# A change to a kernel

A Trainium2 kernel in raw Bass. Each change is traced through the code before it is run; then its result is given, and at the end why.

## The inputs

From the reference program:

~~~python
kernel_name = 'mk_gnn_preln_d1_gnn_r8_af5081'
_drawn_inputs = setup_inputs
def setup_inputs(seed: int=0):
    np.random.seed(seed)
    _w = jnp.asarray
    def _rec_inputs():
        import jax
        import jax.numpy as jnp
        _gk = jax.random.key(seed)
        x = -0.000202 + 1 * jax.random.normal(jax.random.fold_in(_gk, 1), (12500, 128), jnp.float32)
        src = jax.random.randint(jax.random.fold_in(_gk, 2), (200000,), 0, 12500, jnp.int32)
        dst = jax.random.randint(jax.random.fold_in(_gk, 3), (200000,), 0, 12500, jnp.int32)
        _o = jnp.argsort(dst, stable=True)
        src = src[_o]
        dst = dst[_o]
        return (x, src, dst)
    x, src, dst = _rec_inputs()
    def _L0_gnn_setup():
        import jax, jax.numpy as jnp
        import numpy as np
        N, E, F, H, L = (6250, 75000, 128, 128, 5)
        key = jax.random.key(seed)
        ks = jax.random.split(key, 16)
        s = 1.0 / np.sqrt(H)
        u = lambda k, shape: jax.random.uniform(k, shape, jnp.float32, -s, s)
        return {'x': jax.random.normal(ks[0], (N, F), jnp.float32), 'edge_index': jax.random.randint(ks[1], (2, E), 0, N, jnp.int64), 'enc_w1': u(ks[2], (H, F)), 'enc_b1': u(ks[3], (H,)), 'enc_w2': u(ks[4], (H, H)), 'enc_b2': u(ks[5], (H,)), 'conv_w': u(ks[6], (L, H, H)), 'gru_wih': u(ks[7], (3 * H, H)), 'gru_whh': u(ks[8], (3 * H, H)), 'gru_bih': u(ks[9], (3 * H,)), 'gru_bhh': u(ks[10], (3 * H,)), 'dec_w1': u(ks[11], (H, H)), 'dec_b1': u(ks[12], (H,)), 'dec_w2': u(ks[13], (F, H)), 'dec_b2': u(ks[14], (F,))}
    _L0_gnn_all = _L0_gnn_setup()
    _L0_gnn_in = {k: v for k, v in _L0_gnn_all.items() if k in ('enc_w1', 'enc_b1', 'enc_w2', 'enc_b2', 'conv_w', 'gru_wih', 'gru_whh', 'gru_bih', 'gru_bhh', 'dec_w1', 'dec_b1', 'dec_w2', 'dec_b2')}
    del _L0_gnn_all
    return {'x': x, 'src': src, 'dst': dst, 'L0_gnn_enc_w1': _L0_gnn_in['enc_w1'], 'L0_gnn_enc_b1': _L0_gnn_in['enc_b1'], 'L0_gnn_enc_w2': _L0_gnn_in['enc_w2'], 'L0_gnn_enc_b2': _L0_gnn_in['enc_b2'], 'L0_gnn_conv_w': _L0_gnn_in['conv_w'], 'L0_gnn_gru_wih': _L0_gnn_in['gru_wih'], 'L0_gnn_gru_whh': _L0_gnn_in['gru_whh'], 'L0_gnn_gru_bih': _L0_gnn_in['gru_bih'], 'L0_gnn_gru_bhh': _L0_gnn_in['gru_bhh'], 'L0_gnn_dec_w1': _L0_gnn_in['dec_w1'], 'L0_gnn_dec_b1': _L0_gnn_in['dec_b1'], 'L0_gnn_dec_w2': _L0_gnn_in['dec_w2'], 'L0_gnn_dec_b2': _L0_gnn_in['dec_b2']}
def setup_inputs(seed=0):
    import zlib
    import numpy as np
    out = dict(_drawn_inputs(seed))
    spreads = {}
    factors = {'L0_gnn_enc_w1': 3.444,
     'L0_gnn_enc_b1': 5.835,
     'L0_gnn_enc_w2': 3.867,
     'L0_gnn_enc_b2': 9.198,
     'L0_gnn_conv_w': 4.2,
     'L0_gnn_gru_wih': 2.715,
     'L0_gnn_gru_whh': 21.298,
     'L0_gnn_gru_bih': 200.0,
     'L0_gnn_gru_bhh': 200.0,
     'L0_gnn_dec_b1': 8.0,
     'L0_gnn_dec_b2': 4.985}
    for name, (base, spread) in spreads.items():
        noise = np.random.default_rng([zlib.crc32(name.encode()), seed]).standard_normal(out[name].shape)
        drawn = base * np.exp(spread * noise) if base else spread * noise
        out[name] = jnp.asarray(drawn.astype(out[name].dtype))
    for name, factor in factors.items():
        out[name] = (out[name] * factor).astype(out[name].dtype)
    return out
~~~

## The kernel

This version passes the check below. Parts that the changes do not touch are left out, as marked.

~~~python
from contextlib import ExitStack
import concourse.bass as bass
from concourse import mybir
P = 128
F32 = mybir.dt.float32
F32R = mybir.dt.float32r
BF16 = mybir.dt.bfloat16
FP16 = mybir.dt.float16
U8 = mybir.dt.uint8
U16 = mybir.dt.uint16
I16 = mybir.dt.int16
I32 = mybir.dt.int32
ALU = mybir.AluOpType
ACT = mybir.ActivationFunctionType
AX_X = mybir.AxisListType.X
N_NODES = 12500
N_EDGES = 200000
LAYERS = 5
H = 128
EPS = 1e-5
X_PARTS = 4
CHUNK = 512
J = CHUNK // P
CHUNKS = -(-N_NODES // CHUNK)
LAST = CHUNKS - 1
LAST_J = -(-(N_NODES - LAST * CHUNK) // P)
NODES_PAD = LAST * CHUNK + LAST_J * P
BLOCKS = NODES_PAD // P
TILES = -(-N_EDGES // P)
GT = 8
GROUPS = -(-TILES // GT)
GROUP_NODES = NODES_PAD // GROUPS
TILE_NODES = GROUP_NODES // GT
MARGIN = 64
ROWS = P
SHIFTS = 2 * MARGIN
PLACE = 2 * H
STEPS = CHUNK // GROUP_NODES
ITER_TILES = STEPS * GT
TAIL_GROUPS = GROUPS - LAST * STEPS
SLOTS = 4
TILE_COLS = CHUNKS * ITER_TILES
GROUP_COLS = CHUNKS * STEPS
SUM_COLS = CHUNK - MARGIN + SHIFTS + ROWS
DENSE_CHUNKS = 14
FIRST_DENSE = 12
PIECE = 7
PIECES = BLOCKS // PIECE
UNITS = ((0, 4), (4, 7))
STRIP_UNITS = PIECES * len(UNITS)
RING_UNITS = 2 * len(UNITS)
PORTIONS = PIECES // 2
PORTION = 2 * PIECE
AHEAD, FRONT, LIGHT = 6, 12, 7
FIRST_BUILT, FIRST_STRIP, FIRST_PORTION = 6, 9, 0
SUB = 4
SUBS = DENSE_CHUNKS * CHUNK // SUB
SET = 4
SET_NODES = SET * SUB
CHUNK_SETS = CHUNK // SET_NODES
SETS = DENSE_CHUNKS * CHUNK_SETS
EIGHTH = 64
EIGHTHS = CHUNK // EIGHTH
HALF = EIGHTH // 2
EIGHTH_SETS = EIGHTH // SET_NODES
ALL_EIGHTHS = DENSE_CHUNKS * EIGHTHS
ROW = PIECE * EIGHTH
# ... lines 68 to 74 stand in the diff
WIN_ROWS = N_EDGES // GRAIN + 8
FIRST_COLS = -(-TILE_COLS // P)
KEY_TILES = 3 * DENSE_CHUNKS
KEY_BANKS = -(-KEY_TILES // J)
def cuts(n, parts):
    return [(n * i + parts - 1) // parts for i in range(parts + 1)]
X_AT = cuts(LAST, X_PARTS)
assert GROUP_NODES * GROUPS == NODES_PAD and GROUPS % SLOTS == 0 and STEPS == 2 * SLOTS and TAIL_GROUPS == SLOTS
assert PLACE + ROWS + ROWS // 2 <= CHUNK and 2 * (SUM_COLS - CHUNK) <= CHUNK
assert MARGIN <= GROUP_NODES and TILE_NODES * GT == GROUP_NODES and FIRST_DENSE < DENSE_CHUNKS
assert PIECE * PIECES == BLOCKS and PIECES % 2 == 0 and KEYS <= SET_COLS and KEYS < 2048 and 2 * DENSE_CHUNKS % J == 0
assert LAST % (2 * X_PARTS) == 0 and ALL_EIGHTHS % 2 == 0 and SET == 4
W_FOLD, W_HH, W_ENC1, W_ENC2, W_DEC1, W_DEC2 = 0, 3, 7, 8, 10, 11
W_CONV = (9, 6, 12, 13, 14)
W_BLOCKS = 15
W_LATER = 7
B_ENC1, B_ENC2, B_IH, B_HH, B_DEC1 = 0, 1, 2, 5, 8
B_COLS = 9
R, Z, N = 0, 1, 2
DUMP_ROWS = P
G_STEPS = 11
N_LOADS = 4
N_EDGE_LOADS = 4
N_CONSTS = 13
N_FLAGS = 5
def tiles_of(c, s):
    return min(GT, TILES - (c * STEPS + s) * GT) if isinstance(c, int) else GT
def in_turn(a, b):
    n = len(a) + len(b)
    both = [(len(a) and (2 * i + 1) * n / len(a), True, x) for i, x in enumerate(a)]
    both += [(len(b) and (2 * i + 1) * n / len(b), False, x) for i, x in enumerate(b)]
    return [(first, x) for _, first, x in sorted(both)]
def in_stages(*stages, between=None):
    for number in range(CHUNKS + len(stages) - 1):
        for s in reversed(range(len(stages))):
            chunk = number - s
            if stages[s] and 0 <= chunk <= LAST:
                stages[s](chunk, LAST_J if chunk == LAST else J)
        if between:
            between(number)
def wait(engine, semaphore, value):
    if not isinstance(value, int) or value > 0:
        engine.wait_ge(semaphore, value)
class Stage:
    def __init__(self, layer):
        self.layer = layer
        self.first = layer == 0
        self.dense = FIRST_DENSE if self.first else DENSE_CHUNKS
        self.c0 = self.dense
        self.gathered_chunks = LAST - self.dense
        self.steps = GROUPS - self.dense * STEPS
        self.n_pieces = self.dense * PIECES
        self.end = self.steps - LIGHT
        first, end = (self.c0 - 1, STEPS - 1), (LAST, TAIL_GROUPS - 1)
        self.groups = [divmod(g, STEPS) for g in range(first[0] * STEPS + first[1], end[0] * STEPS + end[1] + 1)]
        self.halves = 2 * (end[0] + 1) - (2 * first[0] + first[1] // SLOTS)
        self.staged = end[0] + 1 - first[0]
        self.moves = LAST - self.c0
        self.old_loads = (CHUNKS, 0) if self.first else (self.dense + 1, self.gathered_chunks)
        earlier = [Stage(n) for n in range(layer)]
        self.v = layer * CHUNKS
        self.group = sum(len(e.groups) for e in earlier) - (first[0] * STEPS + first[1])
        self.half = sum(e.halves for e in earlier) - (2 * first[0] + first[1] // SLOTS)
        self.iteration = sum(e.staged for e in earlier) - first[0]
        self.moved = sum(e.moves for e in earlier)
        self.move0 = self.moved - self.c0
        self.carry0 = self.iteration + first[0] - layer - self.c0 + 1
        self.strips = sum(e.dense for e in earlier)
        self.old = [sum(e.old_loads[i] for e in earlier) for i in range(2)]
        self.tiles_before = [sum(tiles_of(c, s) for e in earlier for c, s in e.groups if s % SLOTS == slot) for slot in range(SLOTS)]
        self.spread_gru()
    def sets_to(self, step):
        if step < FIRST_BUILT:
            return -(-CHUNK_SETS * (step + 1) // FIRST_BUILT)
        return min(SETS, CHUNK_SETS - (CHUNK_SETS - SETS) * (step + 1 - FIRST_BUILT) // (self.end - FIRST_BUILT))
    def units_to(self, step):
        all_units = self.dense * STRIP_UNITS
        return max(0, min(all_units, -(-all_units * (step + 1 - FIRST_STRIP) // (self.end - FIRST_STRIP))))
    def widened_to(self, step):
        if step < FIRST_STRIP - 1:
            return 0
        return min(self.dense * STRIP_UNITS, self.units_to(step) + len(UNITS))
# ... lines 157 to 163 left out
        before = AHEAD if step < 0 else self.pieces_to(step - 1)
# ... lines 165 to 167 left out
    def spread_gru(self):
        ready = [(self.strip_end(i) + 2, i) for i in range(self.dense)]
        ready += [((d + 1) * STEPS + (2 if d < self.gathered_chunks - 1 else 1), self.dense + d) for d in range(self.gathered_chunks)]
# ... lines 171 to 174 left out
        for i in range(self.dense - 1):
            assert self.gru_at[i] + 1 <= self.strip_end(i + 1)
        assert self.gru_at[LAST - 1] + 3 == self.gru_at[LAST] == self.steps
# ... lines 178 to 180 left out
        if not isinstance(c, int):
            at = self.c0 + 1
            return c * (2 * 16 * GT) + (self.gathered(at, s) - at * 2 * 16 * GT)
        slot = s % SLOTS
        return 16 * (self.tiles_before[slot] + sum(tiles_of(*g) for g in self.groups if g <= (c, s) and g[1] % SLOTS == slot))
    def bank_of(self, i):
        return i % 2 if 0 < self.layer < LAYERS - 1 else 0
    def bank_free(self, i):
        if i == 0:
            return self.strips - (self.layer > 1)
        return self.strips + i - (0 < self.layer < LAYERS - 1)
    def agg_bank(self, s):
        return 0 if self.first else s % 2
    def number_of(self, chunk):
        return self.order.index(chunk)
    def late_portions(self):
        return list(range((self.dense - 2) * J // PORTION, (self.dense * J - 1) // PORTION + 1))
    def piece(self, i, p):
        if not self.first and isinstance(i, int) and i == 0:
            late = Stage(self.layer - 1).late_portions() + [PORTIONS - 1]
            order = [portion for portion in range(PORTIONS) if portion not in late] + late
            return 2 * order[p // 2] + p % 2
        return p
    def unit(self, i, p, u):
        return (i + self.strips) * STRIP_UNITS + (p * len(UNITS) + u)
    def pieces_loaded(self, i, p):
        return (i + self.strips) * (16 * PIECES // 2) + 16 * (p // 2 + 1)
    def old_loaded(self, d, kind):
        return d * 16 + 16 * (self.old[kind] + 1)
def gnn(nc, x, src, dst, dst_next, firsts, group_firsts, dst_rows, windows, weights, biases, dec_b2, out):
    table = [nc.dram_tensor(f"table{i}", (NODES_PAD, 2 * H), F32, kind="Internal").ap() for i in range(2)]
    folded = nc.dram_tensor("folded", (LAYERS, P, 3 * H), F32, kind="Internal").ap()
    states = nc.dram_tensor("states", (CHUNKS, P, CHUNK), F32, kind="Internal").ap()
    adjacency = nc.dram_tensor("adjacency", (DENSE_CHUNKS, P, PIECES, EIGHTHS * ROW), U8, kind="Internal").ap()
    keys = nc.dram_tensor("keys", (P, 3 * SUBS), F32, kind="Internal").ap()
    sums = nc.dram_tensor("sums", (NODES_PAD + DUMP_ROWS, H), F32, kind="Internal").ap()
    def chunk_rows(rows, c, j):
        if j == J:
            return rows[0:LAST * CHUNK, :].rearrange("(c j p) f -> c p j f", p=P, j=J)[c, :, :, :]
        return rows[LAST * CHUNK:NODES_PAD, :].rearrange("(j p) f -> p j f", p=P)
    def by_tile(tile, j, f=H):
        return tile[:, 0:j * f].rearrange("p (j f) -> p j f", f=f)
    ctx = ExitStack()
    with ctx:
        def sb(name, shape, dt=F32):
            return ctx.enter_context(nc.sbuf_tensor(name, shape, dt))
        def ps(name):
            return ctx.enter_context(nc.psum_tensor(name, [P, CHUNK], F32))
        def sem(name):
            return ctx.enter_context(nc.semaphore(name))
        w = sb("w", [P, W_BLOCKS * H])
        b = sb("b", [P, B_COLS])
        b_rz = sb("b_rz", [P, 2])
        b2_all = sb("b2_all", [P, H])
        ones_all = sb("ones_all", [P, P])
        ones_bf = sb("ones_bf", [P, 1], BF16)
        identity = sb("identity", [P, P])
        src_all = sb("src_all", [P, TILE_COLS], I16)
        dst_rel = sb("dst_rel", [P, TILE_COLS], BF16)
        numbers = sb("numbers", [P, ROWS], BF16)
        starts = sb("starts", [P, GROUP_COLS], I32)
        flags = sb("flags", [P, N_FLAGS])
        n_outside = sb("n_outside", [1, 1], I32)
        src_stage = sb("src_stage", [P, ITER_TILES], I32)
        dst_stage = sb("dst_stage", [P, ITER_TILES])
        rows = sb("rows", [P, H])
        running = sb("running", [P, SUM_COLS])
        chunk_sum = sb("chunk_sum", [P, CHUNK])
        strip_sum = sb("strip_sum", [P, CHUNK])
        h_old = [sb("h_old0", [P, CHUNK]), sb("h_old1", [P, CHUNK])]
        gate_r = sb("gate_r", [P, CHUNK])
        gate_z = sb("gate_z", [P, CHUNK])
        gate_n = sb("gate_n", [P, CHUNK])
        diff = sb("diff", [P, CHUNK])
        h_new = sb("h_new", [P, CHUNK])
        pre_n = gate_r
        table_stage = sb("table_stage", [P, J * 2 * H])
        by_half = table_stage[:, :].bitcast(F32R).rearrange("p (j i f) -> p j i f", i=2, f=H)
        first_states = [h_new, chunk_sum]
        relu_h, decT = gate_n, diff
# ... lines 261 to 266 stand in the diff
        parts = sb("parts", [P, BLOCKS, 2, H], F32R)
        counts = sb("counts", [P, 2, PIECE, CHUNK], F32R)
        raw = sb("raw", [P, 2, EIGHTHS, ROW], U8)
        messages = sb("messages", [P, SLOTS, GT, 2, H], F32R)
        selection = sb("selection", [P, 2, GT, ROWS], F32R)
        taken = [0]
        def carve(elements, dt=F32, size=4):
            at = taken[0]
            taken[0] += (elements * size + 3) // 4
            assert taken[0] <= ROOM
            piece = room[:, at:taken[0]]
            return piece if dt is F32 else piece.bitcast(dt)
        first_room = carve(NODES_PAD + DUMP_ROWS)
        x_rows = first_room[:, 0:NODES_PAD]
        zeros = first_room
        dst_f = carve(TILE_COLS)
        stats = carve(BLOCKS * 6).rearrange("p (k s) -> p k s", s=6)
        mean, rstd, ln_a, ln_b = (carve(BLOCKS) for _ in range(4))
        first_i = carve(FIRST_COLS, I32)
        first_f = carve(FIRST_COLS)
        limit_i = carve(DENSE_CHUNKS, I32)
        limit = carve(DENSE_CHUNKS)
        tile_f = carve(DENSE_CHUNKS)
        tile_i = carve(DENSE_CHUNKS, I32)
        start_f = carve(DENSE_CHUNKS)
        start_i = carve(DENSE_CHUNKS, I32)
        grain_i = carve(DENSE_CHUNKS, I32)
        b2_row = carve(H)[0:1, :]
        lower = carve(P)
        dump_i = carve(1, I32)
        dump = carve(1)
        tile_src = carve(1, I32)
        tile_dst = carve(1)
        tile_row = carve(1)
        tile_dup = carve(1)
        tile_index = carve(1, I32)
        tile_diag, tile_equal, tile_before, tile_messages, tile_sums = (carve(P) for _ in range(5))
        tile_halves = carve(2 * H)
        sum_rows = carve(CHUNK)
        cols_i = carve(ROWS, I32)
        group_firsts_i = carve(GROUP_COLS, I32)
        group_first = carve(GROUP_COLS)
        bases_i = carve(GROUP_COLS, I32)
        assert taken[0] <= BUILD_ROOM
        taken[0] = BUILD_ROOM
        edge_keys = carve(3 * SUBS)
        first_stages = [table_stage[:, :], carve(J * 2 * H)]
        assert taken[0] <= BLOCKS * 2 * H
        taken[0] = BLOCKS * 2 * H
        second = taken[0] + PIECE * CHUNK
        eighth_words = BLOCKS * EIGHTH // 4
        eighth_counts = room[:, second:second + 2 * eighth_words].bitcast(U16).rearrange("p (u k d) -> p u k d", u=2, d=HALF)
        eighth_rows = room[:, second:second + 2 * eighth_words].bitcast(U8).rearrange("p (u n e) -> p u n e", u=2, n=PIECES)
        keys_at = second + 2 * eighth_words
        chunk_keys = [room[:, keys_at:keys_at + 3 * KEY_SETS], h_old[1][:, 0:3 * KEY_SETS]]
# ... lines 322 to 333 stand in the diff
        dst_next_all = dst_next_all_room[:, 0:TILE_COLS]
        t_key = dst_next_all_room[:, 0:SUBS].bitcast(F32)
        limits_i = carve(SUBS, I32)
        t_in = limits_i.bitcast(F32)
        dst_i_room = carve(max(TILE_COLS, SUBS), I32)
        dst_i = dst_i_room[:, 0:TILE_COLS]
        src_i = carve(TILE_COLS, I32)
        limits = carve(SUBS)
        falls = limits[:, 0:TILE_COLS]
        before_limit = [carve(SUBS, BF16, 2) for _ in range(2)]
        tile_dsts = carve(SUBS, I32)
        edges = carve(2 * SUBS, I32)
        fold_stage = edges[:, 0:LAYERS * 3 * H].bitcast(F32).rearrange("p (l e) -> p l e", l=LAYERS)
        t_u = dst_i_room[:, 0:SUBS].bitcast(F32)
        t_high, t_weight = limits, t_in
        def by_sub(values):
            return values.rearrange("p (k e) -> p k e", e=P)
        first_halves = [stage.bitcast(F32R).rearrange("p (j i f) -> p j i f", i=2, f=H) for stage in first_stages]
        edges_of = edges.rearrange("p (k i e) -> p k i e", i=2, e=P)
        agg0_ps, strip_bank = ps("agg_ps"), ps("strip_ps")
        strip_ps = strip_bank[:, :]
        r_ps, z_ps = ps("r_ps"), ps("z_ps")
        four_ps = ctx.enter_context(nc.psum_tensor("four_ps", [P, 4 * CHUNK], F32))
        spare_ps, hn_ps, table_ps, dec_ps = (four_ps[:, i * CHUNK:(i + 1) * CHUNK] for i in range(4))
        agg_ps = [agg0_ps[:, :], spare_ps]
        placed_ps = [agg[:, PLACE:PLACE + ROWS] for agg in agg_ps]
        cols_ps = [agg[:, CHUNK - ROWS // 2:CHUNK] for agg in agg_ps]
        set_ps = [four_ps[:, i * SET_BANKS * CHUNK:(i + 1) * SET_BANKS * CHUNK].rearrange("p (t c) -> p t c", t=SET)[:, :, 0:KEYS] for i in range(2)]
        tr_ps, enc1_ps, enc2_ps = r_ps, z_ps, hn_ps
        key_ps = [dec_ps, strip_ps]
        fold_ps = [agg_ps[1], strip_ps]
        strip_banks = [strip_ps, dec_ps]
        edges_loaded = sem("edges_loaded")
        fold_sum = sem("fold_sum")
        fold_out = sem("fold_out")
        fold_stored = sem("fold_stored")
        fold_loaded = sem("fold_loaded")
        loaded = sem("loaded")
        x_loaded = [sem(f"x_loaded{i}") for i in range(X_PARTS)]
        consts = sem("consts")
        prep = sem("prep")
        hot_limits = sem("hot_limits")
        limit_sum = sem("limit_sum")
        tiles_found = sem("tiles_found")
        tile_dsts_loaded = sem("tile_dsts_loaded")
        windows_found = sem("windows_found")
        windows_loaded = sem("windows_loaded")
        b2_sum = sem("b2_sum")
        keys_made = sem("keys_made")
        keys_turned = sem("keys_turned")
        keys_out = sem("keys_out")
        keys_stored = sem("keys_stored")
        key_cols_there = sem("key_cols_there")
        keys_loaded = [sem("keys_loaded0"), sem("keys_loaded1")]
        weights_again = sem("weights_again")
        flags_sum = sem("flags_sum")
        n_ready = sem("n_ready")
        ln_var = sem("ln_var")
        ln_std = sem("ln_std")
        normed = sem("normed")
        transposed = sem("transposed")
        xT_ready = sem("xT_ready")
        enc1_done = sem("enc1_done")
        encT_ready = sem("encT_ready")
        enc2_done = sem("enc2_done")
        h0_ready = sem("h0_ready")
        first_tables_stored = [sem("first_tables_stored0"), sem("first_tables_stored1")]
        first_states_stored = [sem("first_states_stored0"), sem("first_states_stored1")]
        src_staged = sem("src_staged")
        turns = [sem(f"{name}_turns") for name in ("pool", "act", "pe", "sp")]
        gathered = [sem(f"gathered{i}") for i in range(SLOTS)]
        dst_staged = sem("dst_staged")
        cols_there = sem("cols_there")
        selected = sem("selected")
        summed = sem("summed")
        combined = sem("combined")
        placed = sem("placed")
        agg_added = sem("agg_added")
        chunk_moved = sem("chunk_moved")
        carried = sem("carried")
# ... lines 414 to 464 left out
        def _(sp):
# ... lines 466 to 528 left out
            def load_keys(c):
                wait(sp, hot, (c - 1) * CHUNK_SETS)
                sp.dma_start(chunk_keys[c % 2].rearrange("p (i s) -> p i s", i=3),
                             keys.rearrange("p (i c s) -> c p i s", i=3, s=KEY_SETS)[c, :, :, :]).then_inc(keys_loaded[c % 2], 16)
            def load_piece(k, i, p):
                wait(sp, expanded, (i + k.strips) * STRIP_UNITS + (p - 2) * len(UNITS) + len(UNITS))
# ... lines 535 to 545 left out
            def next_portion(k, portion):
                if k.layer < LAYERS - 1:
                    sp.wait_ge(unit_used, (k.strips + k.dense - 1) * STRIP_UNITS + (portion + 1) * 2 * len(UNITS))
                    stored = max(k.number_of(c) for c in range(portion * PORTION // J, last_chunk_of(portion) + 1))
                    load_portion(k.layer + 1, portion, stored)
            def next_portions(k, step):
                late = k.late_portions()
                for portion in range(PORTIONS - 1):
                    used = (k.dense - 1) * PIECES + 2 * portion + 2
                    if portion not in late and k.pieces_to(step - 2) < used <= k.pieces_to(step - 1):
                        next_portion(k, portion)
                if step == k.gru_at[k.dense - 1] + 5:
                    for portion in late:
                        next_portion(k, portion)
            def first_layer(k):
                following = Stage(1)
                def load_after(i, p):
                    i, p = divmod(i * PIECES + p + 2, PIECES)
                    if i < k.dense:
                        load_piece(k, i, p)
                    else:
                        load_piece(following, i - k.dense, p)
# ... lines 568 to 585 left out
                def after_unit(n):
                    n += len(UNITS)
                    if n < k.dense * STRIP_UNITS and n % len(UNITS) == len(UNITS) - 1:
# ... lines 589 to 683 left out
        def _(pool):
# ... lines 685 to 692 left out
            const(nc.gpsimd.iota(h_old[0][:, 0:KEYS].bitcast(I32), pattern=[[1, KEYS]], base=1, channel_multiplier=0))
# ... lines 694 to 704 left out
            assert n_consts[0] == N_CONSTS
# ... lines 706 to 758 left out
        def _(act):
# ... lines 760 to 800 left out
                last.then_inc(keys_out, 1)
            def gates(v, j):
                n = j * P
                act.wait_ge(gates_ps, 4 * v + 1)
                wait(act, gru, 5 * v)
                nc.scalar.activation(gate_r[:, 0:n], r_ps[:, 0:n], ACT.Sigmoid, bias=b_rz[:, R:R + 1]).then_inc(gates_rz, 1)
                act.wait_ge(gates_ps, 4 * v + 2)
                nc.scalar.activation(gate_z[:, 0:n], z_ps[:, 0:n], ACT.Sigmoid, bias=b_rz[:, Z:Z + 1]).then_inc(gates_rz, 1)
            def candidate(v, j):
                n = j * P
                act.wait_ge(gru, 5 * v + 2)
                nc.scalar.activation(gate_n[:, 0:n], pre_n[:, 0:n], ACT.Tanh, bias=b[:, B_IH + N:B_IH + N + 1]).then_inc(cand, 1)
            def make_table(v, j, rows=table_ps):
                act.wait_ge(table_sum, v + (CHUNKS + 1))
                act.wait_ge(table_stored, 16 * (v + CHUNKS))
                nc.scalar.activation(by_half[:, 0:j, 0, :], by_tile(rows, j), ACT.Copy).then_inc(table_hi, 1)
            def relu_state(v, n, j):
                act.wait_ge(gru, 5 * v + 5)
                wait(act, dec1_done, n)
                nc.scalar.activation(relu_h[:, 0:j * P], h_new[:, 0:j * P], ACT.Relu).then_inc(relu_ready, 1)
            def relu_first(n, j):
                act.wait_ge(dec1_done, n + 1)
                wait(act, dec2_done, n)
                nc.scalar.activation(decT[:, 0:j * P], table_ps[:, 0:j * P], ACT.Relu, bias=b[:, B_DEC1:B_DEC1 + 1]).then_inc(decT_ready, 1)
            def sigmoid_out(n, j):
                act.wait_ge(dec_biased, n + 1)
                nc.scalar.activation(out_stage[:, 0:j * P], out_stage[:, 0:j * P], ACT.Sigmoid).then_inc(dec_sig, 1)
            def count_edges(m):
                eighth, j = divmod(m, EIGHTH_SETS)
                if j == 0:
                    wait(act, counts_stored[eighth % 2], 16 * (eighth // 2))
                act.wait_ge(built, m + 1)
                nc.scalar.activation(eighth_counts[:, eighth % 2, :, j * SET_NODES // 2:(j + 1) * SET_NODES // 2].rearrange("p k (t d) -> p k t d", t=SET),
                                     set_ps[m % 2].rearrange("p t (k d) -> p k t d", d=SUB // 2), ACT.Copy).then_inc(counts_out, 1)
            def expand_unit(k, i, p, u):
                a, e = UNITS[u]
                unit = k.unit(i, p, u)
                act.wait_ge(raw_loaded[p % 2], k.pieces_loaded(i, p))
                if k.first:
                    wait(act, unit_used, unit - (len(UNITS) - 1))
                else:
                    wait(act, unit_used, unit - (RING_UNITS - 1))
                if k.layer == 1 and i == 0 and u == 0:
                    if p == 0:
                        act.wait_ge(unit_used, k.strips * STRIP_UNITS)
                    if p == 1:
                        act.wait_ge(hot, SETS)
                        for side in range(2):
                            act.wait_ge(counts_stored[side], 16 * ALL_EIGHTHS // 2)
                to = counts[:, 0 if k.first else p % 2, a:e, :].rearrange("p k (q d) -> p k q d", d=EIGHTH)
                nc.scalar.activation(to, raw[:, p % 2, :, a * EIGHTH:e * EIGHTH].rearrange("p q (k d) -> p k q d", d=EIGHTH),
                                     ACT.Copy).then_inc(expanded, 1)
            def expand(k, i, p):
                for u in range(len(UNITS)):
                    expand_unit(k, i, p, u)
            def strip_done(k, i):
                act.wait_ge(unit_used, (i + k.strips + 1) * STRIP_UNITS)
                nc.scalar.activation(strip_sum[:, :], strip_banks[k.bank_of(i)], ACT.Copy).then_inc(strip_out, 1)
            def chunk_step(layer, t, v, n, j):
                last_layer = layer == LAYERS - 1
                if t == 1:
                    gates(v, j)
                if t == 2:
                    candidate(v, j)
                if t == 3 and last_layer:
                    relu_state(v, n, j)
                if t == 4:
                    (relu_first(n, j) if last_layer else make_table(v, j))
                if t == 6 and last_layer:
                    sigmoid_out(n, j)
            def first_layer(k):
                following = Stage(1)
                def gru_steps(step, *now):
                    for chunk, t in k.active(step):
                        n, j = k.order.index(chunk), LAST_J if chunk == LAST else J
                        if t in now and t == 2:
                            gates(n, j)
                        if t in now and t == 3:
                            candidate(n, j)
                        if t in now and t == 4:
# ... lines 881 to 888 stand in the diff
                        expand_unit(k, i, *divmod(m, len(UNITS)))
                for step in range(k.steps):
                    gru_steps(step, 2, 3)
                    work = in_turn(range(k.units_to(step - 1), k.units_to(step)), range(k.sets_to(step - 1), k.sets_to(step)))
                    for at, (is_unit, n) in enumerate(work):
                        if at == min(3, len(work) - 1):
                            gru_steps(step, 4)
                        if is_unit:
                            unit_after(n)
                        else:
                            count_edges(n)
                    if not work:
                        gru_steps(step, 4)
                    if step == FIRST_STRIP - 1:
                        expand_unit(k, 0, 0, 0)
                        expand_unit(k, 0, 0, 1)
# ... lines 905 to 912 stand in the diff
                layer = k.layer
                following = None if layer == LAYERS - 1 else Stage(layer + 1)
                def widen(i, p):
                    if i < DENSE_CHUNKS:
                        expand(k, i, p)
                    else:
                        expand(following, 0, p)
                    if p == 0 and i > 0:
                        strip_done(k, i - 1)
                def gru_steps(step):
                    active = k.active(step)
                    for chunk, t in active:
                        if t != 3:
                            chunk_step(layer, t, k.v + k.order.index(chunk), k.order.index(chunk), LAST_J if chunk == LAST else J)
                    for chunk, t in active:
                        if t == 3:
                            chunk_step(layer, t, k.v + k.order.index(chunk), k.order.index(chunk), LAST_J if chunk == LAST else J)
                for i, p in k.pieces_at(-1):
                    widen(i, p)
                for step in range(k.steps):
                    for i, p in k.pieces_at(step):
                        widen(i, p)
                    if not following and step == k.steps - LIGHT:
                        strip_done(k, DENSE_CHUNKS - 1)
                    gru_steps(step)
                for step in range(k.steps, k.steps + G_LAST):
                    gru_steps(step)
            def general():
                def one_chunk(layer, c, j):
                    v = c + layer * CHUNKS
                    gates(v, j)
                    candidate(v, j)
                    if layer < LAYERS - 1:
                        make_table(v, j)
                    else:
                        relu_state(v, c, j)
                        relu_first(c, j)
                        sigmoid_out(c, j)
                for layer in range(LAYERS):
                    one_chunk(layer, 0, J)
                    with act.Fori(1, LAST) as c:
                        one_chunk(layer, c, J)
                    one_chunk(layer, LAST, LAST_J)
            choose(act, general, first_layer, layers)
        @block.vector
        def _(dve):
            n_prep = [0]
            def done(instruction):
                n_prep[0] += 1
                instruction.then_inc(prep, 1)
                dve.wait_ge(prep, n_prep[0])
            def on_each(row, n):
                return row.rearrange("p (t f) -> p t f", t=1).broadcast_to([P, n, row.shape[1]])
            def along(values, n):
                return values.rearrange("p (t f) -> p t f", f=1).broadcast_to([P, values.shape[1], n])
            ops = nc.vector
            dve.wait_ge(edges_loaded, 16 * N_EDGE_LOADS)
            dve.wait_ge(consts, N_CONSTS)
            done(ops.tensor_copy(first_f, first_i))
            done(ops.tensor_copy(limits, limits_i))
            for i in range(FIRST_COLS):
                wait(dve, limit_sum, i - 1)
                ops.tensor_scalar(before_limit[i % 2], limits, first_f[:, i:i + 1], None, ALU.is_gt).then_inc(hot_limits, 1)
            done(ops.tensor_copy(limit, limit_i))
            done(ops.tensor_copy(numbers[:, :], cols_i))
            done(ops.tensor_copy(dump, dump_i))
            dve.wait_ge(limit_sum, FIRST_COLS)
            done(ops.tensor_scalar(tile_f, agg_ps[0][:, 0:DENSE_CHUNKS], -1.0, 0.0, ALU.add, ALU.max))
            ops.tensor_copy(tile_i, tile_f).then_inc(tiles_found, 1)
            def stats_of(c, j):
                for t in range(j):
                    last = ops.bn_stats(stats[:, bass.ds(c * J + t, 1), :].rearrange("p a s -> p (a s)"),
                                        x_rows[:, bass.ds(c * CHUNK + t * H, H)])
                return last
            for i in range(X_PARTS):
                dve.wait_ge(x_loaded[i], 16)
                with dve.Fori(X_AT[i] // 2, X_AT[i + 1] // 2) as pair:
                    stats_of(pair * 2, J)
                    stats_of(pair * 2 + 1, J)
            done(stats_of(LAST, LAST_J))
# ... lines 993 to 1188 left out
            def one_hots(m):
                wait(dve, built, m - HOTS + 1)
                c, at = m // CHUNK_SETS, m % CHUNK_SETS * SET
# ... lines 1192 to 1194 left out
                for t in range(SET):
                    key = of[:, at + t:at + t + 1]
                    weight = of[:, KEY_SETS + at + t:KEY_SETS + at + t + 1]
                    ops.tensor_scalar(key_hot[m % HOTS][:, t, :], key_cols, key, weight, ALU.is_equal, ALU.mult)
                pairs = of[:, 2 * KEY_SETS + at:2 * KEY_SETS + at + SET].bitcast(BF16).rearrange("p (t o f) -> p t o f", o=1, f=2)
                columns = key_cols[:, 0:P].rearrange("p (t o f) -> p t o f", t=1, f=2)
                ops.tensor_tensor(low_hot[m % HOTS].rearrange("p t (o f) -> p t o f", f=2), columns.broadcast_to([P, SET, P // 2, 2]),
                                  pairs.broadcast_to([P, SET, P // 2, 2]), ALU.is_equal).then_inc(hot, 1)
            def first_layer(k):
# ... lines 1204 to 1216 left out
                ops.tensor_copy(key_cols, h_old[0][:, 0:KEYS].bitcast(I32)).then_inc(key_cols_there, 1)
# ... lines 1218 to 1343 left out
        def _(pe):
# ... lines 1345 to 1463 left out
            def build_counts(m):
                pe.wait_ge(hot, m + 1)
                wait(pe, counts_out, m - 1)
                for t in range(SET):
                    last = mm(set_ps[m % 2][:, t, :], low_hot[m % HOTS][:, t, :], key_hot[m % HOTS][:, t, :], start=True, stop=True, skip_group_check=True)
# ... lines 1469 to 1485 left out
            def first_layer(k):
                c0 = k.c0
                following = Stage(1)
                def gru_steps(step, *now):
                    for chunk, t in k.active(step):
# ... lines 1491 to 1493 left out
                        elif chunk < k.dense:
# ... lines 1495 to 1505 left out
                for step in range(k.steps):
# ... lines 1507 to 1511 left out
                    for at, (is_unit, n) in enumerate(work):
                        if at == place_at:
                            place_group(k, c, s)
                        if is_unit:
                            i, m = divmod(n, STRIP_UNITS)
# ... lines 1517 to 1521 left out
                    if step >= k.end:
                        for i, p in k.pieces_at(step):
                            sum_piece(following, i - k.dense, p)
# ... lines 1525 to 1616 left out
HOT_ROOM = SET * KEYS // 2 + SET * P // 2
ROOM = (BLOCKS * 2 * H + 2 * PIECE * CHUNK + 2 * PIECE * CHUNK // 4 + SLOTS * GT * 2 * H + 2 * GT * ROWS)
# ... lines 1619 to 1660 left out
~~~

## The check

Each version is built for the chip and then run in the instruction-level simulator with its race detector on. The run must end, and the outputs must be finite and agree with the reference within bounds. A version can fail by a data race, a semaphore race, a deadlock, NaN or inf, wrong values, a read of memory that it has not written, or a refusal by the build. The simulator fills memory that was never written with NaN and refuses most reads of bytes that still belong to an earlier tile.

## Change 1, to the kernel above

~~~diff
--- before.py
+++ after.py
@@ -68,7 +68,7 @@
 SET_BANKS = SET // 2
 SET_COLS = CHUNK // 2
 G_LAST = 7
-HOTS = 2
+HOTS = 3
 KEYS = BLOCKS * SUB // 2
 KEY_SETS = CHUNK // SUB
 GRAIN = 16
@@ -261,6 +261,7 @@
         out_stage = table_stage[:, 0:CHUNK]
         x_stage = table_stage[:, CHUNK:2 * CHUNK]
         x_norm, xT, encT = gate_r, gate_z, gate_n
+        third_keys = sb("third_keys", [P, SET * KEYS // 2])
         early_room = ExitStack()
         room = early_room.enter_context(nc.sbuf_tensor("room", [P, ROOM + HOT_ROOM], F32))
         early_room.close()
@@ -322,12 +323,14 @@
         assert keys_at + 3 * KEY_SETS <= second + PIECE * CHUNK
         hot_words, low_words = SET * KEYS // 2, SET * P // 2
         w_later = w[:, W_LATER * H:W_BLOCKS * H]
-        key_rooms = [room[:, ROOM:ROOM + hot_words], w_later[:, 0:hot_words]]
-        low_rooms = [room[:, ROOM + hot_words:ROOM + HOT_ROOM], w_later[:, hot_words:hot_words + low_words]]
+        key_rooms = [room[:, ROOM:ROOM + hot_words], w_later[:, 0:hot_words], third_keys[:, :]]
+        third_at = hot_words + low_words + KEYS // 2
+        low_rooms = [room[:, ROOM + hot_words:ROOM + HOT_ROOM], w_later[:, hot_words:hot_words + low_words],
+                     w_later[:, third_at:third_at + low_words]]
         key_hot = [r.bitcast(BF16).rearrange("p (t k) -> p t k", t=SET) for r in key_rooms]
         low_hot = [r.bitcast(BF16).rearrange("p (t k) -> p t k", t=SET) for r in low_rooms]
         key_cols = w_later[:, hot_words + low_words:hot_words + low_words + KEYS // 2].bitcast(FP16)
-        assert hot_words + low_words + KEYS // 2 <= (W_BLOCKS - W_LATER) * H and 3 * KEY_SETS <= CHUNK
+        assert third_at + low_words <= (W_BLOCKS - W_LATER) * H and 3 * KEY_SETS <= CHUNK
         t_low = carve(SUBS)
         start = t_low[:, 0:GROUP_COLS]
         dst_next_all_room = carve(max(TILE_COLS, SUBS), I32)
@@ -881,8 +884,8 @@
                             make_table(n, j, r_ps)
                 def unit_after(n):
                     i, m = divmod(n, STRIP_UNITS)
-                    if m == 0 and i > 0:
-                        strip_done(k, i - 1)
+                    if m == STRIP_UNITS - 1:
+                        strip_done(k, i)
                     n += len(UNITS)
                     if n < k.dense * STRIP_UNITS:
                         i, m = divmod(n, STRIP_UNITS)
@@ -905,8 +908,6 @@
                     if step >= k.end:
                         for i, p in k.pieces_at(step):
                             expand(following, i - k.dense, p)
-                            if p == 0:
-                                strip_done(k, k.dense - 1)
                 for step in range(k.steps, k.steps + G_LAST):
                     gru_steps(step, 2, 3, 4)
             def layers(k):
~~~

### Trace

1. The diff, in order.
 - `HOTS` goes from 2 to 3, which sets the slot index `m % HOTS` and the wait `m - HOTS + 1`.
 - `third_keys`, a new SBUF tensor [128, 392] F32, is allocated before `room`.
 - `key_rooms` gains `third_keys`. `low_rooms` gains `w_later[:, third_at:third_at + low_words]`. The assertion changes to match.
 - ACT `unit_after` calls `strip_done(k, i)` at the last unit of strip i, not `strip_done(k, i - 1)` at the first unit of the next strip. This touches `strip_sum`, the strip bank, `unit_used` and `strip_out`.
 - ACT no longer calls `strip_done(k, k.dense - 1)` in the piece loop after `k.end`.

2. Shapes. BLOCKS = 12544/128 = 98, so KEYS = 196. `hot_words` = 392 and `low_words` = 256. `key_cols` takes words 648 to 746 of `w_later`, and the third low slot takes 746 to 1002. `w_later` has 8*128 = 1024 words, so the assertion holds and no slot overlaps. Bitcast to BF16, `third_keys` gives 784 = 4*196 elements, and the low slot gives 512 = 4*128. Start offsets are whole words. Both views are SBUF, legal for the DVE writer and for the PE operands.

3. Space in bytes. `w` 7680; small constants with `identity`, `ones_all`, `b2_all` about 1582; `src_all`, `dst_rel`, `numbers`, `starts` 7456; `flags`, `n_outside`, stages and `rows` 1048; `running` 2816; `chunk_sum`, `strip_sum` 4096; `h_old` 4096; three gates 6144; `diff`, `h_new` 4096; `table_stage` 4096. That is about 43110. `room` is (44288 + 648)*4 = 179744. The old total is about 222854 and the new about 224422, plus padding. The Trainium skill's SBUF page gives 224 KiB = 229376 active, and about 208 KiB after a 16 KiB descriptor scratch. The old total already exceeds 212992, so this build must use a smaller reserve, whose size is not printed. Against 229376 about 4.9 KB remain. No overflow follows from the printed lines, but the margin is a risk.

4. Can the later tensors land on `third_keys`? It is allocated before `early_room` opens and stays in `ctx`. `parts` through `selection` total 44288 words, starting where `room` started, so they are above it. The first hot slot stays at `room[:, ROOM:...]`, beyond those tensors. No alias.

5. Slot reuse. DVE does `wait(dve, built, m - HOTS + 1)`, now m-2. For m = 0, 1, 2 there is no wait, with slots 0, 1, 2 fresh. For m = 3, slot 0 was read by set 0, and `built >= 1` covers it. For m = 200, slot 2 was read by set 197, and `built >= 198` covers it. For m = 447, slot 0 was read by set 444, and `built >= 445` covers it. The increment of `built` is in left-out lines; ACT's `act.wait_ge(built, m + 1)` fixes one increment per set.

6. The PE side. `build_counts(m)` waits `hot >= m + 1` and reads both arrays at `m % HOTS`, matching the writer. The PSUM side keeps `m % 2` and `wait(pe, counts_out, m - 1)`: set m-2 has been evacuated. That pair does not depend on HOTS.

7. Does DVE running one set further ahead let `chunk_keys` be replaced early? `load_keys(c)` waits `hot >= (c - 1) * 32`, and `hot` is incremented by DVE's last read for the set. Chunk c-2 has been fully read by DVE at that count. PE does not read `chunk_keys`. This closes.

8. The new low slot spans weight blocks 12.8 to 14.8, so it newly overwrites the end of block 12 and most of blocks 13 and 14, which are `W_CONV[3]` and `W_CONV[4]`. Who needs them? The fold code and the `weights_again` reload are left out. `key_cols` already overwrote the first part of block 12 (`W_CONV[2]`) before set 0, and the other slots covered 7 to 12, including the needed `W_DEC1` and `W_DEC2`, so folding has to precede this use for block 12 and a reload must follow the sets. The folded products go to the `folded` DRAM tensor for all LAYERS. Nothing printed shows a read of block 13 or 14 after set 2 starts. This remains the least visible ordering.

9. Would the reload race with the third slot? Formerly set 447 used the `w_later` slot, so a correct reload had to follow all 448 builds. Now sets 445 and 446 are the last two in `w_later`, both earlier. A wait sufficient before is still sufficient.

10. Can the earlier `strip_done` hang ACT? STRIP_UNITS = 14. At n = 13, it waits `unit_used >= 14`. The same call of `unit_after` then expands unit 15, whose layer-0 wait is `unit - (len(UNITS) - 1)` = 14. So ACT already waited for that exact count at that point. Units 12 and 13 were expanded before, so PE can use them. A middle strip, n = 97, waits 98, equal to the expansion wait of unit 99.

11. The last strip is different, because unit 167 expands nothing. It now waits `unit_used >= 168`. Units proceed at 168 over 84 steps, two per step, so 166 and 167 fall in step 92, before `end` = 93. Both were expanded at units 164 and 165. Set builds that precede unit 167 in the common `in_turn` order need earlier `counts_out`, which ACT has issued. The pattern is that of the other strips, where ACT also stops for unit n in its own item. No cycle is found.

12. `strip_done` overwrites `strip_sum` without a reader wait. Does moving it from step 16 + 7i to step 15 + 7i break the read of the former strip? The GRU readiness is `strip_end(i) + 2`. Taking the strip's last step, 15 + 7i, the dense readiness is 17, 24, ..., 94, and gathered ones are 10, 18, ..., 90, 97. A spacing of three yields the final 94, 97, 100, of which the assertion demands 97 and 100. For strip 6 the start is about 61, with its gate work at 62; strip 7 ends at 64. Strip 5 is about 53, against 57. PE therefore reads the old sum well before its last unit of the next strip, and the `unit_used` wait on ACT, whose value is unchanged, orders the overwrite. The exact definition of `strip_end` is left out, but a later value for the last strip misses the final assertion.

13. The strip bank. Layer 0 uses bank 0, and `bank_free(i)` = i, so PE starts strip i after `strip_out >= i`. ACT gives strip i-1's increment earlier now. For layer 1 strip 0 the need is 12, now given in step 92 ahead of the expansions of `following`. The count stays 12 for layer 0: one call per strip, i = 0..11, at n = 13, 27, ..., 167. The removed call at `p == 0` is replaced exactly by n = 167, so nothing is doubled or lost.

14. Weighing. The riskiest new access is DVE writing the third one-hot slot while PE may read it, closed by `wait(dve, built, m - HOTS + 1)`. The earlier strip copy keeps its `unit_used` threshold. The remaining doubts are the size of the SBUF reserve and the unseen users of weight blocks 13 and 14. Neither gives a shown fault, so the forecast is a pass.

Verdict before the run: it passes the check (chance of passing: 81 in 100).

### Result

The version passed the check. It also gave the right result on a Trainium2 chip.

## Why change 1 passed

A near version read memory that it had not written, or went out of bounds:

~~~text
RuntimeError: Attempt to read data for sbuf tensor room (id: 33) accessed memory that's potentially conflicting with
  - third_hots (line 226, 
~~~

From that version to this one:

~~~diff
--- before.py
+++ after.py
@@ -262,4 +262,5 @@
         x_stage = table_stage[:, CHUNK:2 * CHUNK]
         x_norm, xT, encT = gate_r, gate_z, gate_n
+        third_keys = sb("third_keys", [P, SET * KEYS // 2])
         early_room = ExitStack()
         room = early_room.enter_context(nc.sbuf_tensor("room", [P, ROOM + HOT_ROOM], F32))
@@ -323,12 +324,12 @@
         hot_words, low_words = SET * KEYS // 2, SET * P // 2
         w_later = w[:, W_LATER * H:W_BLOCKS * H]
-        third_hots = sb("third_hots", [P, hot_words + low_words])
-        key_rooms = [room[:, ROOM:ROOM + hot_words], w_later[:, 0:hot_words], third_hots[:, 0:hot_words]]
+        key_rooms = [room[:, ROOM:ROOM + hot_words], w_later[:, 0:hot_words], third_keys[:, :]]
+        third_at = hot_words + low_words + KEYS // 2
         low_rooms = [room[:, ROOM + hot_words:ROOM + HOT_ROOM], w_later[:, hot_words:hot_words + low_words],
-                     third_hots[:, hot_words:hot_words + low_words]]
+                     w_later[:, third_at:third_at + low_words]]
         key_hot = [r.bitcast(BF16).rearrange("p (t k) -> p t k", t=SET) for r in key_rooms]
         low_hot = [r.bitcast(BF16).rearrange("p (t k) -> p t k", t=SET) for r in low_rooms]
         key_cols = w_later[:, hot_words + low_words:hot_words + low_words + KEYS // 2].bitcast(FP16)
-        assert hot_words + low_words + KEYS // 2 <= (W_BLOCKS - W_LATER) * H and 3 * KEY_SETS <= CHUNK
+        assert third_at + low_words <= (W_BLOCKS - W_LATER) * H and 3 * KEY_SETS <= CHUNK
         t_low = carve(SUBS)
         start = t_low[:, 0:GROUP_COLS]
@@ -884,6 +885,6 @@
                 def unit_after(n):
                     i, m = divmod(n, STRIP_UNITS)
-                    if m == 0 and i > 0:
-                        strip_done(k, i - 1)
+                    if m == STRIP_UNITS - 1:
+                        strip_done(k, i)
                     n += len(UNITS)
                     if n < k.dense * STRIP_UNITS:
@@ -908,6 +909,4 @@
                         for i, p in k.pieces_at(step):
                             expand(following, i - k.dense, p)
-                            if p == 0:
-                                strip_done(k, k.dense - 1)
                 for step in range(k.steps, k.steps + G_LAST):
                     gru_steps(step, 2, 3, 4)
~~~

The easiest place to break was where the third one-hot slot lives. `early_room.close()` frees the room's bytes, and `parts` through `selection` take 25088 + 7168 + 1792 + 8192 + 2048 = 44288 words, exactly ROOM. In the near version, `third_hots` of 648 words came next, so by stack order it covered `room[:, ROOM:ROOM + HOT_ROOM]`, the one-hots of slot 0. The message names this pair: a read of `room` conflicting with `third_hots`. The overlap is also a real hazard by the code: `wait(dve, built, m - HOTS + 1)` asks nothing for m = 2, so that write need not follow PE's read of set 0. That harm on a chip was not run.

The passing version allocates `third_keys` before `early_room` opens, so `room` starts above it. The third low slot is words 746 to 1002 of `w_later`, after `key_cols` at 648 to 746 and within 1024. Reuse is ordered: set 3 needs `built` >= 1, and set 447 needs 445. The deciding rule comes from the code's allocation order, and the message confirms it: a tensor allocated after the close may share the room's bytes, while slot 0 is still live there.

The earlier strip copy keeps its `unit_used` threshold.

The trace in hindsight. The forecast was right. Step 4 decided it, with step 2 for the low slot and step 5 for reuse.

Step 10 is false: "STRIP_UNITS = 14". PIECES is 14 and each piece has two units, so it is 28. The first copy is at n = 27 and waits 28, equal to unit 29's wait.

Step 11 is false: "`unit_used >= 168`" and "two per step" should be 336 and four; units 332 to 335 fall in step 92.

Step 13 is false: "n = 13, 27, ..., 167" should be 27, 55, ..., 335. Twelve calls remain.

Steps 8 and 9 rested on the left-out fold and reload, and step 12 on the left-out `strip_end` and merge. The pass settles the SBUF fit doubted in step 3; the simulator and chip runs showed no harm from overwriting blocks 13 and 14.

To carry over. When a ring gains a slot beside a tensor whose allocation is closed early but whose views stay live, place the new tensor by allocation order and add up the words of everything allocated after the close. Then check the first trips, where the reuse wait asks nothing.
